# A change to a kernel

A Trainium2 kernel in Tile. Each change is traced through the code before it is run; then its result is given, and at the end why.

## The inputs

From the reference program:

~~~python
kernel_name = 'mk_seq_preln_d1_jaxref_r4_da95c1'
_drawn_inputs = setup_inputs
def setup_inputs(seed: int=0):
    np.random.seed(seed)
    _w = jnp.asarray
    def _L0_attn_setup():
        import jax, jax.numpy as jnp
        import numpy as np
        B, S, D = (4, 512, 256)
        key = jax.random.key(seed)
        k1, k2, k3, k4 = jax.random.split(key, 4)
        x = jax.random.normal(k1, (B, S, D), dtype=jnp.float32)
        Qw = jax.random.normal(k2, (D, D), dtype=jnp.float32) / 40
        Kw = jax.random.normal(k3, (D, D), dtype=jnp.float32) / 40
        Vw = jax.random.normal(k4, (D, D), dtype=jnp.float32) / 40
        return {'x': x, 'Qw': Qw, 'Kw': Kw, 'Vw': Vw}
    _L0_attn_in = _L0_attn_setup()
    def _L0_ffn_setup():
        import jax, jax.numpy as jnp
        import numpy as np
        D_IN, D_H, D_OUT = (256, 256, 256)
        D_MOE = 1024
        N_EXPERTS = 8
        TOP_K = 2
        key = jax.random.key(seed)
        ks = jax.random.split(key, 10)
        s = lambda d: 1.0 / np.sqrt(d)
        x = jax.random.normal(ks[0], (2, 512, D_IN), dtype=jnp.float32)
        W_in = jax.random.normal(ks[1], (D_IN, D_H), dtype=jnp.float32) * s(D_IN)
        b_in = jnp.zeros((D_H,), jnp.float32)
        W_gate = jax.random.normal(ks[2], (D_H, N_EXPERTS), dtype=jnp.float32) * s(D_H)
        b_gate = jnp.zeros((N_EXPERTS,), jnp.float32)
        W1 = jax.random.normal(ks[3], (N_EXPERTS, D_H, D_MOE), dtype=jnp.float32) * s(D_H)
        b1 = jnp.zeros((N_EXPERTS, D_MOE), jnp.float32)
        W2 = jax.random.normal(ks[4], (N_EXPERTS, D_MOE, D_H), dtype=jnp.float32) * s(D_MOE)
        b2 = jnp.zeros((N_EXPERTS, D_H), jnp.float32)
        W_out = jax.random.normal(ks[5], (D_H, D_OUT), dtype=jnp.float32) * s(D_H)
        b_out = jnp.zeros((D_OUT,), jnp.float32)
        return {'x': x, 'W_in': W_in, 'b_in': b_in, 'W_gate': W_gate, 'b_gate': b_gate, 'W1': W1, 'b1': b1, 'W2': W2, 'b2': b2, 'W_out': W_out, 'b_out': b_out}
    _L0_ffn_in = _L0_ffn_setup()
    _d = {'L0_attn_x': _L0_attn_in['x'], 'L0_attn_Qw': _L0_attn_in['Qw'], 'L0_attn_Kw': _L0_attn_in['Kw'], 'L0_attn_Vw': _L0_attn_in['Vw'], 'L0_ffn_W_in': _L0_ffn_in['W_in'], 'L0_ffn_b_in': _L0_ffn_in['b_in'], 'L0_ffn_W_gate': _L0_ffn_in['W_gate'], 'L0_ffn_b_gate': _L0_ffn_in['b_gate'], 'L0_ffn_W1': _L0_ffn_in['W1'], 'L0_ffn_b1': _L0_ffn_in['b1'], 'L0_ffn_W2': _L0_ffn_in['W2'], 'L0_ffn_b2': _L0_ffn_in['b2'], 'L0_ffn_W_out': _L0_ffn_in['W_out'], 'L0_ffn_b_out': _L0_ffn_in['b_out']}
    _x0 = _d['L0_attn_x']
    _d['L0_attn_x'] = jax.random.normal(jax.random.fold_in(jax.random.key(seed), 1), (1, 4096, 256), dtype=_x0.dtype)
    del _x0
    return _d
def setup_inputs(seed=0):
    import zlib
    import numpy as np
    out = dict(_drawn_inputs(seed))
    spreads = {'L0_ffn_b_in': (0.0, 0.1),
     'L0_ffn_b_gate': (0.0, 0.1),
     'L0_ffn_b1': (0.0, 0.1),
     'L0_ffn_b2': (0.0, 0.1),
     'L0_ffn_b_out': (0.0, 0.1)}
    factors = {}
    for name, (base, spread) in spreads.items():
        noise = np.random.default_rng([zlib.crc32(name.encode()), seed]).standard_normal(out[name].shape)
        drawn = base * np.exp(spread * noise) if base else spread * noise
        out[name] = jnp.asarray(drawn.astype(out[name].dtype))
    for name, factor in factors.items():
        out[name] = (out[name] * factor).astype(out[name].dtype)
    return out
~~~

## The kernel

This version passes the check below.

~~~python
from contextlib import ExitStack
from functools import partial
import concourse.bass as bass
import concourse.tile as tile
from concourse import mybir
from concourse.bass import ds, ts
from concourse.masks import make_identity, make_upper_triangular
from concourse._compat import with_exitstack
F32 = mybir.dt.float32
I32 = mybir.dt.int32
AF = mybir.ActivationFunctionType
ALU = mybir.AluOpType
AX = mybir.AxisListType
SP = mybir.EngineType.SP
P = 128
EPS = 1e-5
MASKED = -1e38
TB = 512
QB = 256
NS = 24
SB = 256
SH = 128
SQR = 64
TOPK = 2
SQ = 32
LATE = 2
USUAL = 6
CALM = 4
TURNED = (4, 2)
KT = VT = 8
@with_exitstack
def preln_attention_moe_kernel(
    ctx: ExitStack,
    tc: tile.TileContext,
    x: bass.AP,
    Qw: bass.AP,
    Kw: bass.AP,
    Vw: bass.AP,
    W_in: bass.AP,
    b_in: bass.AP,
    W_gate: bass.AP,
    b_gate: bass.AP,
    W1: bass.AP,
    b1: bass.AP,
    W2: bass.AP,
    b2: bass.AP,
    W_out: bass.AP,
    b_out: bass.AP,
    out: bass.AP,
):
    nc = tc.nc
    _, S, D = x.shape
    NE, _, FF = W1.shape
    NT = S // P
    NB = S // TB
    TPB = TB // P
    ND = D // P
    NF = FF // P
    QSCALE = 1.0 / D**0.5
    R = S + SB
    assert TOPK * LATE * TB // NE >= SB
    REST = TOPK * S - SB
    NBLK = (REST - NE * (SB - SQR)) // SB
    NHALF = (REST - NE * (SH - SQR)) // SH - NBLK * (SB // SH)
    NPAIR = ((REST - NE) // SQR + NE - (NBLK * SB + NHALF * SH) // SQR + 1) // 2
    NONE = TOPK * S
    NFULL = -((NE * (SB - 1) - TOPK * (S - LATE * TB)) // SB)
    SU = SB // P
    xs = x.rearrange("o (b t p) d -> (o b) p t d", t=TPB, p=P)
    outs = out.rearrange("o (n p) d -> (o n) p d", p=P)
    const = ctx.enter_context(tc.tile_pool(name="const", bufs=1))
    stream = ctx.enter_context(tc.tile_pool(name="stream", bufs=1))
    dram = ctx.enter_context(tc.tile_pool(name="dram", bufs=1, space=bass.MemoryType.DRAM))
    attn = ctx.enter_context(tc.tile_pool(name="attn", bufs=1))
    psum = ctx.enter_context(tc.tile_pool(name="psum", bufs=1, space=bass.MemoryType.PSUM))
    def ps_mm(name):
        return psum.tile([P, TB], F32, tag="mm", name=name, bufs=4)
    def ps_tr(name):
        return psum.tile([P, TB], F32, tag="tr", name=name, bufs=2)
    def ps_o(name):
        return psum.tile([P, TB], F32, tag="o", name=name, bufs=2)
    rows = dram.tile([TOPK * (S + P), D], F32, name="rows")
    slots = dram.tile([NE * R, 1], I32, name="slots")
    bias1 = dram.tile([NE * P, NF], F32, name="bias1")
    parts = dram.tile([TOPK * S, D], F32, name="parts")
    zeros = const.tile([P, P], F32, tag="zeros", name="zeros")
    nc.vector.memset(zeros, 0.0)
    pw = ps_mm("warm")
    for _ in range(5):
        done = nc.tensor.matmul(
            pw[:, :QB],
            lhsT=zeros,
            rhs=zeros.unsqueeze(1).to_broadcast([P, QB // P, P]),
            start=True,
            stop=True,
        )
        tc.keep_in_program_order(done)
    xb = [stream.tile([P, TPB, D], F32, tag=f"x{b}", name=f"x{b}") for b in range(NB)]
    def load_square(w, name):
        t = const.tile([P, ND, w.shape[1]], F32, tag=name, name=name)
        nc.sync.dma_start(out=t, in_=w.rearrange("(c p) e -> p c e", p=P))
        return t
    def square(name):
        return attn.tile([P, ND, D], F32, tag="sq", name=name, bufs=4)
    def load_row(v, name):
        t = const.tile([P, v.shape[0]], F32, tag=name, name=name)
        nc.sync.dma_start(out=t, in_=v.partition_broadcast(P))
        return t
    kw_sb, qw_sb = square("kw"), square("qw")
    for t, w in ((kw_sb, Kw), (qw_sb, Qw)):
        nc.scalar.dma_start(out=t, in_=w.rearrange("(c p) e -> p c e", p=P))
    for j in range(TPB):
        nc.sync.dma_start(out=xb[0][:, j, :], in_=xs[0][:, j, :])
    vw_sb = load_square(Vw, "vw")
    nc.sync.dma_start(out=xb[1], in_=xs[1])
    DG = D + NE
    win_sb = const.tile([P, ND, DG], F32, tag="win", name="win")
    nc.sync.dma_start(out=win_sb[:, :, :D], in_=W_in.rearrange("(c p) e -> p c e", p=P))
    wgate_sb = load_square(W_gate, "wgate")
    NBR = NE * NF + ND
    brows = const.tile([NBR, P], F32, tag="brows", name="brows")
    nc.sync.dma_start(out=brows[: NE * NF, :], in_=b1.rearrange("e (f p) -> (e f) p", p=P))
    nc.sync.dma_start(out=brows[NE * NF :, :], in_=b_in.rearrange("(c p) -> c p", p=P))
    for b in range(2, NB):
        nc.sync.dma_start(out=xb[b], in_=xs[b])
    wout_sb = load_square(W_out, "wout")
    bgate_bc = load_row(b_gate, "bgate")
    bin_bc = load_row(b_in, "bin")
    bout_bc = load_row(b_out, "bout")
    ident = const.tile([P, P], F32, tag="ident", name="ident")
    make_identity(nc, ident)
    mask = const.tile([P, P], F32, tag="mask", name="mask")
    nc.gpsimd.memset(mask, 0.0)
    nc.gpsimd.affine_select(
        out=mask,
        in_=mask,
        compare_op=ALU.is_ge,
        fill=MASKED,
        base=0,
        pattern=[[1, P]],
        channel_multiplier=-1,
    )
    ones = const.tile([P, P], F32, tag="ones", name="ones")
    nc.gpsimd.memset(ones, 1.0)
    half = const.tile([P, NT], F32, tag="half", name="half")
    nc.gpsimd.memset(half, -0.5)
    def prepare_biases():
        ptb = ps_tr("pbias")
        nc.tensor.transpose(ptb[:, :NBR], brows, ident[:NBR, :NBR])
        biasT = const.tile([P, NBR], F32, tag="biasT", name="biasT")
        nc.scalar.copy(biasT, ptb[:, :NBR])
        nc.sync.dma_start(
            out=bias1.rearrange("(e p) f -> p e f", p=P),
            in_=biasT[:, : NE * NF].rearrange("p (e f) -> p e f", f=NF),
        )
        winT = piece("winT", ND, D)
        for k in range(ND):
            pt = ps_tr(f"pwin{k}")
            for c in range(ND):
                nc.tensor.transpose(pt[:, ts(c, P)], win_sb[:, c, ts(k, P)], ident)
            nc.scalar.copy(winT[:, k, :], pt[:, :D])
        for c in range(ND):
            pg = ps_o(f"pwg{c}")
            for k in range(ND):
                nc.tensor.matmul(
                    pg[:, :NE],
                    lhsT=winT[:, k, ts(c, P)],
                    rhs=wgate_sb[:, k, :],
                    start=(k == 0),
                    stop=(k == ND - 1),
                )
            nc.vector.tensor_copy(win_sb[:, c, D:], pg[:, :NE])
        binc = piece("binc", ND, P)
        nc.vector.tensor_copy(
            binc, biasT[:, NE * NF :].unsqueeze(2).to_broadcast([P, ND, P])
        )
        pg = ps_o("pbg")
        for k in range(ND):
            nc.tensor.matmul(
                pg[:, :NE],
                lhsT=binc[:, k, :],
                rhs=wgate_sb[:, k, :],
                start=(k == 0),
                stop=(k == ND - 1),
            )
        nc.vector.tensor_tensor(bgate_bc, pg[:, :NE], bgate_bc, ALU.add)
    stats = ctx.enter_context(tc.tile_pool(name="stats", bufs=4))
    lns = [
        tuple(
            const.tile([P, NT, w], F32, tag=f"ln{k}{s}", name=f"ln{k}{s}")
            for s, w in (("mv", 2), ("rstd", 1), ("shift", 1))
        )
        for k in range(2)
    ]
    def ln_stats(k, t):
        st = stats.tile([P, 6], F32, tag="bn", name=f"bn{k}_{t}")
        nc.vector.bn_stats(out=st, in_=xb[t // TPB][:, t % TPB, :])
        nc.vector.bn_aggr(out=lns[k][0][:, t, :], in_=st)
    def ln_rstd(k, b):
        s = ts(b, TPB)
        mv, rstd, _ = lns[k]
        nc.gpsimd.tensor_scalar_add(rstd[:, s, 0], mv[:, s, 1], EPS)
        nc.gpsimd.tensor_tensor(rstd[:, s, 0], rstd[:, s, 0], half[:, s], ALU.pow)
    def ln_rows(k, b, fill=None):
        mv, rstd, shift = lns[k]
        z = attn.tile([P, TPB, D], F32, tag=f"z{k}", name=f"z{k}_{b}", bufs=1)
        def shifts():
            s = ts(b, TPB)
            return nc.vector.scalar_tensor_tensor(
                shift[:, s, :], mv[:, s, 0:1], -1.0, rstd[:, s, :], ALU.mult, ALU.mult
            )
        def normalize(j):
            t = b * TPB + j
            return nc.vector.tensor_scalar(
                z[:, j, :], xb[b][:, j, :], rstd[:, t, :], shift[:, t, :], ALU.mult, ALU.add
            )
        todo = [shifts] + [partial(normalize, j) for j in range(TPB)]
        if fill is None:
            for do in todo:
                do()
        else:
            fill += todo
        return z
    def turn(k, b, z, zT):
        for c in range(ND):
            pt = ps_tr(f"pz{k}_{b}_{c}")
            for j in range(TPB):
                nc.tensor.transpose(pt[:, ts(j, P)], z[:, j, ts(c, P)], ident)
            nc.vector.tensor_copy(zT[:, c, :], pt)
    def squares_todo(to, of):
        return [
            partial(nc.vector.transpose, to[ts(f, SQ)][..., ts(q, SQ)], of[ts(q, SQ)][..., ts(f, SQ)])
            for f in range(P // SQ)
            for q in range(P // SQ)
        ]
    def rows_todo(hT, h):
        return squares_todo(
            hT.rearrange("p c (u s) -> p c u s", s=P), h.rearrange("p u (c f) -> p c u f", f=P)
        )
    share = [const.tile([P, NT], F32, tag=f"share{k}", name=f"share{k}") for k in range(TOPK)]
    seen = const.tile([P, NE], F32, tag="seen0", name="seen0")
    nc.gpsimd.memset(seen, 0.0)
    def enter(b, zT, pool, behind=False):
        hr = pool.tile([P, TPB, D], F32, tag="hr", name=f"hr{b}", bufs=1)
        lg = pool.tile([P, TPB, NE], F32, tag="lg", name=f"lg{b}", bufs=2)
        for j in range(TPB):
            ph = ps_mm(f"ph{b}_{j}")
            for c in range(ND):
                done = nc.tensor.matmul(
                    ph[:, :DG],
                    lhsT=zT[:, c, ts(j, P)],
                    rhs=win_sb[:, c, :],
                    start=(c == 0),
                    stop=(c == ND - 1),
                )
                if behind:
                    tc.keep_in_program_order(done)
                    behind = False
            nc.vector.tensor_tensor(lg[:, j, :], ph[:, D:DG], bgate_bc, ALU.add)
            nc.vector.tensor_tensor(hr[:, j, :], ph[:, :D], bin_bc, ALU.add)
        for k in range(TOPK):
            put = nc.sync.dma_start(
                out=rows[ts(b, TOPK * TB), :].rearrange("(t p k) d -> p t k d", p=P, k=TOPK)[
                    :, :, k, :
                ],
                in_=hr,
            )
            if b == NB - 1:
                tc.add_to_no_dep_group("last", put.ins)
        return lg
    def route(b, lg, seen, pool, behind=False):
        def small(name, w=1):
            return pool.tile([P, TPB, w], F32, tag=name, name=f"{name}{b}", bufs=2)
        def wide(a):
            return a.to_broadcast([P, TPB, NE])
        top = [small(f"top{k}") for k in range(TOPK)]
        hot = [small(f"hot{k}", NE) for k in range(TOPK)]
        prob, best = small("prob", NE), small("best")
        nc.vector.tensor_reduce(best, lg, AX.X, ALU.max)
        nc.vector.tensor_tensor(lg, lg, wide(best), ALU.subtract)
        nc.scalar.activation(prob, lg, AF.Exp)
        left = prob
        for k in range(TOPK):
            nc.vector.tensor_reduce(top[k], left, AX.X, ALU.max)
            nc.vector.tensor_tensor(hot[k], left, wide(top[k]), ALU.is_equal)
            nc.vector.tensor_tensor(hot[k], hot[k], rank, ALU.mult)
            nc.vector.tensor_reduce(best, hot[k], AX.X, ALU.max)
            nc.vector.tensor_tensor(hot[k], hot[k], wide(best), ALU.is_equal)
            if k == 0:
                left = small("left", NE)
                nc.vector.scalar_tensor_tensor(left, hot[0], -2.0, prob, ALU.mult, ALU.add)
        both = small("both", NE)
        nc.vector.tensor_tensor(both, hot[0], hot[1], ALU.add)
        past = small("past", NE)
        nc.vector.tensor_copy(past[:, 0, :], seen)
        for j in range(1, TPB):
            nc.vector.tensor_tensor(past[:, j, :], past[:, j - 1, :], both[:, j - 1, :], ALU.add)
        now = const.tile([P, NE], F32, tag=f"seen{b + 1}", name=f"seen{b + 1}")
        nc.vector.tensor_tensor(now, past[:, TPB - 1, :], both[:, TPB - 1, :], ALU.add)
        pk = ps_o(f"pk{b}")
        pkv = pk[:, : TPB * NE]
        done = nc.tensor.matmul(
            pkv, lhsT=before, rhs=both.rearrange("p t e -> p (t e)"), start=True, stop=False
        )
        if behind:
            tc.keep_in_program_order(done)
        nc.tensor.matmul(
            pkv, lhsT=ones, rhs=past.rearrange("p t e -> p (t e)"), start=False, stop=True
        )
        place = small("place", NE)
        nc.vector.tensor_tensor(
            place, pkv.rearrange("p (t e) -> p t e", e=NE), first, ALU.add
        )
        for k in range(TOPK):
            nc.vector.tensor_tensor(hot[k], hot[k], place, ALU.mult)
            at, ati = small(f"at{k}"), pool.tile(
                [P, TPB], I32, tag=f"ati{k}", name=f"ati{k}_{b}", bufs=2
            )
            nc.vector.tensor_reduce(at, hot[k], AX.X, ALU.add)
            nc.vector.tensor_copy(ati, at[:, :, 0])
            for j in range(TPB):
                put = nc.gpsimd.indirect_dma_start(
                    out=slots,
                    out_offset=bass.IndirectOffsetOnAxis(ap=ati[:, j : j + 1], axis=0),
                    in_=assign[:, b * TPB + j, k : k + 1],
                    in_offset=None,
                )
                tc.declare_no_dep(put.ins, group="slots", reason="slots are distinct")
                tc.add_to_no_dep_group("slots", put.ins)
                if b == NB - 1:
                    tc.add_to_no_dep_group("last", put.ins)
        tot = small("tot")
        nc.vector.tensor_tensor(tot, top[0], top[1], ALU.add)
        nc.vector.reciprocal(tot, tot)
        for k in range(TOPK):
            nc.vector.tensor_tensor(
                share[k][:, ts(b, TPB)], top[k][:, :, 0], tot[:, :, 0], ALU.mult
            )
        nc.gpsimd.tensor_tensor(
            xb[b], xb[b], bout_bc.unsqueeze(1).to_broadcast([P, TPB, D]), ALU.add
        )
        return now
    def piece(name, *shape):
        return attn.tile([P, *shape], F32, tag="s", name=name, bufs=NS)
    zT = [attn.tile([P, ND, TB], F32, tag="kt", name=f"zT{b}", bufs=KT) for b in range(NB)]
    vb = [attn.tile([P, TPB, D + 1], F32, tag="v", name=f"v{b}", bufs=VT) for b in range(NB)]
    qk_sb = attn.tile([P, ND, D], F32, tag="qk", name="qk")
    qT = {}
    def prepare_scores():
        wT = {}
        for name, w in (("qwT", qw_sb), ("kwT", kw_sb)):
            wT[name] = square(name)
            pt = ps_tr(f"p{name}")
            for h in range(ND):
                for c in range(ND):
                    nc.tensor.transpose(pt[:, ts(h * ND + c, P)], w[:, c, ts(h, P)], ident)
            nc.scalar.copy(wT[name].rearrange("p h d -> p (h d)"), pt)
        for c in range(ND):
            pp = ps_mm(f"pqk{c}")
            for h in range(ND):
                done = nc.tensor.matmul(
                    pp[:, :D],
                    lhsT=wT["qwT"][:, h, ts(c, P)],
                    rhs=wT["kwT"][:, h, :],
                    start=(h == 0),
                    stop=(h == ND - 1),
                )
            nc.vector.tensor_scalar_mul(qk_sb[:, c, :], pp[:, :D], QSCALE)
        return done
    def stats0(b):
        for t in range(b * TPB, (b + 1) * TPB):
            ln_stats(0, t)
        ln_rstd(0, b)
    def project(b):
        qT[b] = attn.tile([P, ND, TB], F32, tag="qT", name=f"qT{b}", bufs=2)
        for o in range(ND):
            pp = ps_mm(f"pq{b}_{o}")
            for c in range(ND):
                nc.tensor.matmul(
                    pp,
                    lhsT=qk_sb[:, c, ts(o, P)],
                    rhs=zT[b][:, c, :],
                    start=(c == 0),
                    stop=(c == ND - 1),
                )
            done = nc.vector.tensor_copy(qT[b][:, o, :], pp)
        nc.gpsimd.memset(vb[b][:, :, D : D + 1], 1.0)
        for j in range(TPB):
            pv = ps_o(f"pv{b}_{j}")
            for c in range(ND):
                nc.tensor.matmul(
                    pv[:, :D],
                    lhsT=zT[b][:, c, ts(j, P)],
                    rhs=vw_sb[:, c, :],
                    start=(c == 0),
                    stop=(c == ND - 1),
                )
            nc.scalar.copy(vb[b][:, j, :D], pv[:, :D])
        return done
    KU = QB // P
    QPB = TB // QB
    def scores(g, fill=()):
        b, q = divmod(g, QPB)
        parts_of = max(g - 1, 1)
        ss, mx = [], None
        top = attn.tile([P, QB], F32, tag="top", name=f"top{g}", bufs=2)
        for c in range(g + 1):
            ps = ps_mm(f"ps{g}_{c}")
            s = piece(f"s{g}_{c}", KU, QB)
            ss.append(s)
            for u in range(KU):
                kt = c * KU + u
                lo = u * P if c == g else 0
                for d in range(ND):
                    nc.tensor.matmul(
                        ps[:, u * QB + lo : (u + 1) * QB],
                        lhsT=zT[kt // TPB][:, d, ts(kt % TPB, P)],
                        rhs=qT[b][:, d, q * QB + lo : (q + 1) * QB],
                        start=(d == 0),
                        stop=(d == ND - 1),
                    )
            flat = s.rearrange("p u q -> p (u q)")
            if c < g:
                nc.scalar.copy(flat, ps)
                if c == 0:
                    mx = flat
                else:
                    old = mx
                    mx = attn.tile([P, TB], F32, tag="mx", name=f"mx{g}_{c}", bufs=2)
                    done = nc.vector.tensor_tensor(mx, ps, old, ALU.max)
                    for do in fill[len(fill) * (c - 1) // parts_of : len(fill) * c // parts_of]:
                        tc.keep_in_program_order(done)
                        done = do()
                    if fill:
                        tc.keep_in_program_order(done)
                continue
            for u in range(KU):
                on = slice(u * P, (u + 1) * P)
                nc.vector.tensor_tensor(
                    s[:, u, on], ps[:, u * QB + u * P : u * QB + (u + 1) * P], mask, ALU.add
                )
                if u + 1 < KU:
                    nc.scalar.copy(s[:, u, (u + 1) * P :], ps[:, u * QB + (u + 1) * P : (u + 1) * QB])
            if mx is None:
                nc.vector.tensor_copy(top, s[:, 0, :])
            else:
                nc.vector.tensor_tensor(top, mx[:, :QB], mx[:, QB:], ALU.max)
                nc.vector.tensor_tensor(top, top, s[:, 0, :], ALU.max)
            for u in range(1, KU):
                nc.vector.tensor_tensor(
                    top[:, u * P :], top[:, u * P :], s[:, u, u * P :], ALU.max
                )
        def finish(behind=False):
            pt = ps_tr(f"pt{g}")
            for u in range(KU):
                done = nc.tensor.transpose(pt[:, ts(u, P)], top[:, ts(u, P)], ident)
                if behind:
                    tc.keep_in_program_order(done)
                    behind = False
            m = attn.tile([P, KU], F32, tag="m", name=f"m{g}", bufs=2)
            nc.vector.tensor_reduce(
                m, pt[:, :QB].rearrange("p (u k) -> p u k", k=P), AX.X, ALU.max
            )
            pm = ps_tr(f"pmax{g}")
            for u in range(KU):
                nc.tensor.transpose(pm[:, ts(u, P)], m[:, u : u + 1].to_broadcast([P, P]), ident)
            for c in range(g + 1):
                s = ss[c]
                if c < g:
                    nc.vector.tensor_tensor(
                        s, s, pm[:, :QB].unsqueeze(1).to_broadcast([P, KU, QB]), ALU.subtract
                    )
                    nc.scalar.activation(s, s, AF.Exp)
                    continue
                for u in range(KU):
                    nc.vector.tensor_tensor(
                        s[:, u, u * P :], s[:, u, u * P :], pm[:, u * P : QB], ALU.subtract
                    )
                    nc.scalar.activation(s[:, u, u * P :], s[:, u, u * P :], AF.Exp)
        return ss, finish
    def attend(g, ss, between):
        po = [ps_o(f"po{g}_{u}") for u in range(KU)]
        for c in range(g + 1):
            for k in range(KU):
                kt = c * KU + k
                for u in range(k if c == g else 0, KU):
                    nc.tensor.matmul(
                        po[u][:, : D + 1],
                        lhsT=ss[c][:, k, ts(u, P)],
                        rhs=vb[kt // TPB][:, kt % TPB, :],
                        start=(kt == 0),
                        stop=(kt == g * KU + u),
                    )
            for do in between.get(c, ()):
                do()
        for u in range(KU):
            t = g * KU + u
            rinv = attn.tile([P, 1], F32, tag="rinv", name=f"rinv{t}", bufs=4)
            nc.vector.reciprocal(rinv, po[u][:, D : D + 1])
            xt = xb[t // TPB][:, t % TPB, :]
            nc.vector.scalar_tensor_tensor(
                xt, po[u][:, :D], rinv, xt, ALU.mult, ALU.add
            )
            ln_stats(1, t)
    def plan(k, seen, n, size, spare, taken=None):
        def row8(name, dt=F32):
            return const.tile([P, NE], dt, tag=name + k, name=name + k)
        def table(name, *w, dt=F32):
            return const.tile([P, n, *w], dt, tag=name + k, name=name + k)
        def over_blocks(a):
            return a.unsqueeze(1).to_broadcast([P, n, NE])
        pn = ps_o("pn" + k)
        nc.tensor.matmul(pn[:, :NE], lhsT=ones, rhs=seen, start=True, stop=True)
        count, need = row8("count", I32), row8("need")
        nc.vector.tensor_scalar_add(count, pn[:, :NE], float(spare))
        nc.vector.tensor_single_scalar(
            count, count, size.bit_length() - 1, ALU.arith_shift_right
        )
        nc.vector.tensor_copy(need, count)
        if taken is not None:
            nc.vector.tensor_tensor(need, need, taken, ALU.subtract)
        upto, start = row8("upto"), row8("start")
        nc.vector.tensor_tensor_scan(upto, ones[:, :NE], need, 0.0, ALU.mult, ALU.add)
        nc.vector.tensor_tensor(start, upto, need, ALU.subtract)
        now = row8("now")
        nc.vector.tensor_scalar(now, start, -1.0, float(n), ALU.mult, ALU.add)
        nc.vector.tensor_scalar_max(now, now, 0.0)
        nc.vector.tensor_tensor(now, now, need, ALU.min)
        if taken is not None:
            nc.vector.tensor_tensor(now, now, taken, ALU.add)
            nc.vector.tensor_tensor(start, start, taken, ALU.subtract)
        index = blocks[:, :n].unsqueeze(2)
        grid = table("grid", NE)
        nc.vector.tensor_tensor(
            grid, over_blocks(upto), index.to_broadcast([P, n, NE]), ALU.is_le
        )
        whose, base = table("whose", 1), table("base", 1)
        nc.vector.tensor_reduce(whose, grid, AX.X, ALU.add)
        nc.vector.tensor_scalar_min(whose, whose, float(NE - 1))
        nc.vector.tensor_tensor(
            grid, over_blocks(number), whose.to_broadcast([P, n, NE]), ALU.is_equal
        )
        nc.vector.tensor_tensor(grid, grid, over_blocks(start), ALU.mult)
        nc.vector.tensor_reduce(base, grid, AX.X, ALU.add)
        nc.vector.tensor_tensor(base, index, base, ALU.subtract)
        nc.vector.tensor_scalar(base, base, float(S // size), float(size), ALU.min, ALU.mult)
        nc.vector.scalar_tensor_tensor(base, whose, float(R), base, ALU.mult, ALU.add)
        whose_i, base_i = table("whose_i", dt=I32), table("base_i", dt=I32)
        nc.vector.tensor_copy(whose_i, whose[:, :, 0])
        nc.vector.tensor_copy(base_i, base[:, :, 0])
        total = const.tile([P, 1], I32, tag="total" + k, name="total" + k)
        nc.vector.tensor_copy(total, upto[:, NE - 1 :])
        return whose_i, base_i, now, total
    def plan_late(seen, early):
        def row8(name):
            return const.tile([P, NE], F32, tag=name + "z", name=name + "z")
        def one(name, dt=F32):
            return const.tile([P, 1], dt, tag=name + "z", name=name + "z")
        counts = const.tile([P, 2, NE], F32, tag="countz", name="countz")
        nc.vector.tensor_tensor(counts[:, 0, :], seen, early, ALU.subtract)
        nc.vector.tensor_copy(counts[:, 1, :], seen)
        pn = ps_o("pnz")
        nc.tensor.matmul(
            pn[:, : 2 * NE],
            lhsT=ones,
            rhs=counts.rearrange("p t e -> p (t e)"),
            start=True,
            stop=True,
        )
        most, hot = one("most"), row8("hot")
        nc.vector.tensor_reduce(most, pn[:, :NE], AX.X, ALU.max)
        nc.vector.tensor_tensor(hot, pn[:, :NE], most.to_broadcast([P, NE]), ALU.is_equal)
        nc.vector.tensor_tensor(hot, hot, rank[:, 0, :], ALU.mult)
        nc.vector.tensor_reduce(most, hot, AX.X, ALU.max)
        nc.vector.tensor_tensor(hot, hot, most.to_broadcast([P, NE]), ALU.is_equal)
        whose, base, part = one("whose"), one("base"), row8("part")
        nc.vector.tensor_tensor(part, hot, number, ALU.mult)
        nc.vector.tensor_reduce(whose, part, AX.X, ALU.add)
        nc.vector.tensor_tensor(part, hot, pn[:, NE : 2 * NE], ALU.mult)
        nc.vector.tensor_reduce(base, part, AX.X, ALU.add)
        nc.vector.tensor_scalar_add(base, base, -float(SB))
        nc.vector.scalar_tensor_tensor(base, whose, float(R), base, ALU.mult, ALU.add)
        whose_i, base_i = one("whose_i", I32), one("base_i", I32)
        nc.vector.tensor_copy(whose_i, whose)
        nc.vector.tensor_copy(base_i, base)
        rest = row8("rest")
        nc.vector.scalar_tensor_tensor(rest, hot, -float(SU), seen, ALU.mult, ALU.add)
        return (whose_i, base_i), rest
    def take_late():
        at = nc.values_load(
            tables["z"][1][:1, :1],
            engines=[SP],
            min_val=0,
            max_val=NE * R - SB,
            skip_runtime_bounds_check_because=sure,
        )
        where = slots[ds(at, SB), :].rearrange("(p u) o -> p (u o)", u=SU)
        nc.sync.dma_start(out=late_slot, in_=where)
        put = nc.sync.dma_start(out=where, in_=none)
        tc.add_to_no_dep_group("last", put.ins)
    sure = "whose and base are clamped when they are computed"
    AHEAD = 3
    ALONE = AHEAD + 4
    tables = {}
    blocks_work = [("a", n) for n in range(NFULL)] + [("b", n) for n in range(NBLK - NFULL)]
    halves_work = [("c", m) for m in range(NHALF)]
    work, blocks_work = blocks_work[:ALONE], blocks_work[ALONE:]
    for m in range(USUAL):
        work.append(("d", m))
        for k in range((NBLK - ALONE) * (m + 1) // USUAL - (NBLK - ALONE) * m // USUAL):
            work.append(blocks_work.pop(0))
            if k < NHALF * (m + 1) // USUAL - NHALF * m // USUAL:
                work.append(halves_work.pop(0))
    work.append(("z", 0))
    more = [("d", m) for m in range(USUAL, NPAIR)]
    HOMES = (KT + VT) // 4
    def sets_of(item):
        return 2 if item[0] == "d" else 1
    def fetch_rows(item):
        k, m = item
        su = (SH if k in "cd" else SB) // P
        name = f"{k}{m}"
        if k == "z":
            return late_slot, gather_rows(item, late_slot)
        slot = const.tile([P, su], I32, tag="slot", name=f"slot_{name}", bufs=10)
        parties = sets_of(item)
        rest = P // parties
        for j in range(parties):
            at = nc.values_load(
                tables[k][1][:1, parties * m + j : parties * m + j + 1],
                engines=[SP],
                min_val=0,
                max_val=NE * R - su * rest,
                skip_runtime_bounds_check_because=sure,
            )
            get = nc.sync.dma_start(
                out=slot[ts(j, rest), :],
                in_=slots[ds(at, su * rest), :].rearrange("(p u) o -> p (u o)", u=su),
            )
            if k == "a":
                tc.declare_no_dep(
                    get.ins, group="last", reason="full blocks' slots are others"
                )
        return slot, gather_rows(item, slot)
    def gather_rows(item, slot):
        k, m = item
        name, su = f"{k}{m}", slot.shape[1]
        h = piece(f"h_{name}", su, D)
        for u in range(su):
            get = nc.gpsimd.indirect_dma_start(
                out=h[:, u, :],
                out_offset=None,
                in_=rows,
                in_offset=bass.IndirectOffsetOnAxis(ap=slot[:, u : u + 1], axis=0),
            )
            if k == "a":
                tc.declare_no_dep(get.ins, group="last", reason="full blocks' rows are others")
        return h
    used = 0
    def fetch_weights(item, homes=None):
        nonlocal used
        k, m = item
        parties = sets_of(item)
        sets, c2 = [], square(f"c2_{k}{m}")[:, 0, :]
        es = [
            nc.values_load(
                tables[k][0][:1, parties * m + j : parties * m + j + 1],
                engines=[SP],
                min_val=0,
                max_val=NE - 1,
                skip_runtime_bounds_check_because=sure,
            )
            for j in range(parties)
        ]
        if homes is None:
            homes = [(("kt", KT), ("v", VT))[(used + j) // 2 % 2] for j in range(parties)]
            used += parties
        for j, (e, (home, bufs)) in enumerate(zip(es, homes)):
            w1 = [
                attn.tile([P, FF], F32, tag=home, name=f"w1_{k}{m}_{j}_{c}", bufs=bufs)
                for c in range(ND)
            ]
            for c in range(ND):
                nc.sync.dma_start(
                    out=w1[c], in_=W1[ds(e, 1), ts(c, P), :].rearrange("o p f -> p (o f)")
                )
            c1 = const.tile([P, NF], F32, tag="c1", name=f"c1_{k}{m}_{j}", bufs=7)
            nc.sync.dma_start(out=c1, in_=bias1[ds(e * P, P), :])
            sets.append((w1, [], c1))
        for j, (e, (home, bufs)) in enumerate(zip(es, homes)):
            for c in range(2):
                w2 = attn.tile(
                    [P, NF // 2, D], F32, tag=home, name=f"w2_{k}{m}_{j}_{c}", bufs=bufs
                )
                nc.sync.dma_start(
                    out=w2,
                    in_=W2[ds(e, 1), ts(c, FF // 2), :].rearrange("o (f p) d -> p (o f) d", p=P),
                )
                sets[j][1].append(w2)
            rest = P // parties
            nc.sync.dma_start(
                out=c2[ts(j, rest), :], in_=b2[ds(e, 1), :].to_broadcast([rest, D])
            )
        return sets, c2
    steady = False
    def pin(done):
        if steady:
            tc.keep_in_program_order(done)
    def squares(to, of):
        for do in squares_todo(to, of):
            pin(do())
    def turn_rows(item, h):
        k, m = item
        su = h.shape[1]
        hT = piece(f"hT_{k}{m}", ND, su * P)
        for do in rows_todo(hT, h):
            pin(do())
        return hT
    def hidden(item, got, hT, behind=()):
        k, m = item
        _, _, sets, _ = got
        if k in "cd":
            for finish in behind:
                finish()
            return hidden_half(f"{k}{m}", sets, hT)
        w1, _, c1 = sets[0]
        mid, behind = [], list(behind)
        for f in range(NF):
            if f % 2 == 0:
                mid.append(piece(f"mid_{k}{m}_{f}", 2, SB))
            pm = ps_mm(f"pm_{k}{m}_{f}")
            for c in range(ND):
                pin(
                    nc.tensor.matmul(
                        pm[:, :SB],
                        lhsT=w1[c][:, ts(f, P)],
                        rhs=hT[:, c, :],
                        start=(c == 0),
                        stop=(c == ND - 1),
                    )
                )
            pin(
                nc.scalar.activation(
                    mid[f // 2][:, f % 2, :], pm[:, :SB], AF.Relu, bias=c1[:, f : f + 1]
                )
            )
            if f > 2:
                for finish in behind[:2]:
                    finish()
                behind = behind[2:]
        return [mid[f // 2][:, f % 2, :] for f in range(NF)], ()
    def hidden_half(name, sets, hT):
        rest = P // len(sets)
        raw = attn.tile([P, FF], F32, tag="z1T", name=f"raw_{name}", bufs=1)
        for i in range(FF // TB):
            pm = ps_mm(f"pm_{name}_{i}")
            for c in range(ND):
                for j, (w1, _, _) in enumerate(sets):
                    pin(
                        nc.tensor.matmul(
                            pm[ts(j, rest), :],
                            lhsT=hT[:, c, ts(j, rest)],
                            rhs=w1[c][:, ts(i, TB)],
                            start=(c == 0),
                            stop=(c == ND - 1),
                        )
                    )
            pin(nc.scalar.copy(raw[:, ts(i, TB)], pm))
        mid = attn.tile([P, NF, P], F32, tag="qT", name=f"mid_{name}", bufs=2)
        squares(mid, raw.rearrange("p (b f) -> p b f", f=P))
        for j, (_, _, c1) in enumerate(sets[1:], 1):
            for f in range(NF):
                on = mid[:, f, ts(j, rest)]
                pin(
                    nc.vector.tensor_scalar(on, on, c1[:, f : f + 1], 0.0, ALU.add, ALU.max)
                )
        def finish(f):
            on = mid[:, f, :rest]
            pin(nc.scalar.activation(on, on, AF.Relu, bias=sets[0][2][:, f : f + 1]))
        return [mid[:, f, :] for f in range(NF)], [partial(finish, f) for f in range(NF)]
    def contribute(item, got, mid):
        k, m = item
        slot, h, sets, c2 = got
        su = h.shape[1]
        rest = P // len(sets)
        y = attn.tile([P, su, D], F32, tag="mx" if su > 1 else "y", name=f"y_{k}{m}", bufs=2)
        for u in range(su):
            name = f"pe_{k}{m}_{u}"
            pe = ps_o(name) if u else ps_tr(name)
            for f in range(NF):
                for j, (_, w2, _) in enumerate(sets):
                    pin(
                        nc.tensor.matmul(
                            pe[ts(j, rest), :D],
                            lhsT=mid[f][:, ts(u, P)][:, ts(j, rest)],
                            rhs=w2[f // (NF // 2)][:, f % (NF // 2), :],
                            start=(f == 0),
                            stop=(f == NF - 1),
                        )
                    )
            pin(nc.vector.tensor_tensor(y[:, u, :], pe[:, :D], c2, ALU.add))
            put = nc.gpsimd.indirect_dma_start(
                out=parts,
                out_offset=bass.IndirectOffsetOnAxis(ap=slot[:, u : u + 1], axis=0),
                in_=y[:, u, :],
                in_offset=None,
                bounds_check=NONE - 1,
                oob_is_err=False,
            )
            tc.declare_no_dep(put.ins, group="parts", reason="assignments are distinct")
            tc.add_to_no_dep_group("parts", put.ins)
            if k == "z":
                tc.declare_no_dep(put.ins, group="out", reason="late tokens are others")
    stats0(0)
    ready = prepare_scores()
    first_rows = ln_rows(0, 0)
    with tc.issue_after(ready.ins):
        turn(0, 0, first_rows, zT[0])
    ready = project(0)
    with tc.issue_after(ready.ins):
        stats0(1)
    before = const.tile([P, P], F32, tag="before", name="before")
    make_upper_triangular(nc, before, 1.0, diag=False)
    rank = const.tile([P, TPB, NE], F32, tag="rank", name="rank")
    first = const.tile([P, TPB, NE], F32, tag="first", name="first")
    number = const.tile([P, NE], F32, tag="number", name="number")
    for e in range(NE):
        nc.gpsimd.memset(rank[:, :, e : e + 1], float(NE - e))
        nc.gpsimd.memset(first[:, :, e : e + 1], float(e * R))
        nc.gpsimd.memset(number[:, e : e + 1], float(e))
    none = const.tile([P, SU], I32, tag="none", name="none")
    nc.gpsimd.memset(none, NONE)
    late_slot = const.tile([P, SU], I32, tag="late_slot", name="late_slot")
    blocks = const.tile([P, NFULL], F32, tag="blocks", name="blocks")
    nc.gpsimd.iota(
        blocks, [[1, NFULL]], base=0, channel_multiplier=0, allow_small_or_imprecise_dtypes=True
    )
    assign = const.tile([P, NT, TOPK], I32, tag="assign", name="assign")
    nc.gpsimd.iota(assign, [[TOPK * P, NT], [1, TOPK]], base=0, channel_multiplier=TOPK)
    empty = attn.tile([P, NE * R // P], I32, tag="s", name="empty", bufs=NS)
    nc.gpsimd.memset(empty, NONE)
    nc.sync.dma_start(out=slots.rearrange("(p n) o -> p (n o)", p=P), in_=empty)
    zero = piece("zero", D)
    nc.gpsimd.memset(zero, 0.0)
    nc.sync.dma_start(
        out=rows[TOPK * (S - LATE * TB) :, :].rearrange("(t p) d -> p t d", p=P),
        in_=zero.unsqueeze(1).to_broadcast([P, TOPK * (LATE * TPB + 1), D]),
    )
    prepare_biases()
    row, finish = scores(0)
    finish()
    ahead = ln_rows(0, 1)
    fill, lg, got, hTs = [], None, {}, {}
    for g in range(NT // KU):
        b, q = divmod(g, QPB)
        between = {}
        nxt = None
        if g + 1 < NT // KU:
            nxt, finish = scores(g + 1, fill)
            if g < CALM:
                finish()
            else:
                between[1] = [partial(finish, True)]
        fill = []
        if q == 0 and b == NB - 1:
            early = seen
            tables["a"] = plan("a", early, NFULL, SB, 0)
            for n in range(AHEAD + 1):
                got[n] = fetch_rows(work[n])
        if q == 0 and b > 0:
            def send(behind=False):
                nonlocal lg
                lg = enter(b - 1, z1T, attn, behind)
            if b - 1 < TURNED[1]:
                turn(1, b - 1, rows1, z1T)
                send()
            else:
                between[4] = [partial(send, True)]
        if q == 0 and b == NB - 1:
            def fetch_first():
                for n in range(AHEAD):
                    got[n] += fetch_weights(work[n])
            between[5] = [fetch_first]
            weighed = AHEAD
        elif q == 0 and b + 1 < TURNED[0]:
            turn(0, b + 1, ahead, zT[b + 1])
        if q == 1 and b == NB - 1:
            def find():
                nonlocal seen
                seen = route(b - 1, lg, seen, attn, True)
            between[8] = [find]
        attend(g, row, between)
        row = nxt
        if q == 0 and b + 1 < NB:
            project(b + 1)
            if b > 0:
                seen = route(b - 1, lg, seen, attn)
        if q == 0 and b + 2 < NB:
            stats0(b + 2)
            by_dve = b + 2 >= TURNED[0]
            ahead = ln_rows(0, b + 2, fill if by_dve else None)
            if by_dve:
                fill += rows_todo(zT[b + 2], ahead)
        if q == QPB - 1:
            ln_rstd(1, b)
            z1T = attn.tile([P, ND, TB], F32, tag="z1T", name=f"z1T{b}", bufs=1)
            by_dve = TURNED[1] <= b < NB - 1
            rows1 = ln_rows(1, b, fill if by_dve else None)
            if by_dve:
                fill += rows_todo(z1T, rows1)
    HT = TPB // 2
    yps, accs = {}, {}
    def collect(b):
        for i in range(2):
            home, bufs = (("kt", KT), ("v", VT))[i]
            yp = attn.tile([P, HT, TOPK, D], F32, tag=home, name=f"yp{b}_{i}", bufs=bufs)
            part = parts[ds((b * TPB + i * HT) * P * TOPK, HT * P * TOPK), :].rearrange(
                "(t p k) d -> p t k d", p=P, k=TOPK
            )
            step = 1 if b == 0 else HT
            for j in range(0, HT, step):
                get = nc.sync.dma_start(out=yp[:, j : j + step], in_=part[:, j : j + step])
                if b < NB - LATE:
                    tc.add_to_no_dep_group("out", get.ins)
            yps[b, i] = yp
    def add_up(b):
        for i in range(2):
            acc = accs[b, i] = piece(f"acc{b}_{i}", HT, D)
            for j in range(HT):
                t = b * TPB + i * HT + j
                pin(nc.scalar.mul(acc[:, j, :], yps[b, i][:, j, 0, :], share[0][:, t : t + 1]))
                pin(
                    nc.vector.scalar_tensor_tensor(
                        acc[:, j, :],
                        yps[b, i][:, j, 1, :],
                        share[1][:, t : t + 1],
                        acc[:, j, :],
                        ALU.mult,
                        ALU.add,
                    )
                )
    def gather(b):
        pts = [ps_tr(f"pa{b}_{c}") for c in range(ND)]
        if b > 0:
            add_up(b)
        for i in range(2):
            for j in range(HT):
                for c in range(ND):
                    nc.tensor.transpose(
                        pts[c][:, ts(i * HT + j, P)], accs[b, i][:, j, ts(c, P)], ident
                    )
        aT = [piece(f"aT{b}_{c}", TB) for c in range(ND)]
        for c in range(ND):
            nc.scalar.copy(aT[c], pts[c])
        return aT
    def leave(b, aT):
        for i in range(2):
            ot = piece(f"ot{b}_{i}", HT, D)
            for j in range(HT):
                pf = ps_mm(f"pf{b}_{i}_{j}")
                for c in range(ND):
                    nc.tensor.matmul(
                        pf[:, :D],
                        lhsT=aT[c][:, ts(i * HT + j, P)],
                        rhs=wout_sb[:, c, :],
                        start=(c == 0),
                        stop=(c == ND - 1),
                    )
                t = i * HT + j
                nc.vector.tensor_tensor(ot[:, j, :], pf[:, :D], xb[b][:, t, :], ALU.add)
                if b == NB - 1:
                    nc.sync.dma_start(out=outs[b * TPB + t], in_=ot[:, j, :])
            if b < NB - 1:
                t = b * TPB + i * HT
                nc.sync.dma_start(out=outs[t : t + HT].rearrange("t p d -> p t d"), in_=ot)
    for n in range(AHEAD):
        hTs[n] = turn_rows(work[n], got[n][1])
    mid, behind = hidden(work[0], got[0], hTs.pop(0))
    for n, item in enumerate(work):
        steady = n >= AHEAD
        if n == AHEAD:
            take_late()
            quarters_left = nc.values_load(
                tables["d"][3][:1, :1],
                min_val=0,
                max_val=2 * NPAIR,
                skip_runtime_bounds_check_because="the sum of the experts' quarters",
            )
        if n + AHEAD + 1 < len(work):
            got[n + AHEAD + 1] = fetch_rows(work[n + AHEAD + 1])
        while weighed < len(work) and sum(map(sets_of, work[n : weighed + 1])) <= HOMES:
            got[weighed] += fetch_weights(
                work[weighed], [("v", VT)] if work[weighed][0] == "z" else None
            )
            weighed += 1
        following = None
        if n + 2 < len(work):
            following, behind = hidden(work[n + 1], got[n + 1], hTs.pop(n + 1), behind)
        if n == 0:
            turn(1, NB - 1, rows1, z1T)
            lg = enter(NB - 1, z1T, attn)
        if n == 1:
            seen = route(NB - 1, lg, seen, attn)
            tables["z"], seen = plan_late(seen, early)
            tables["b"] = plan("b", seen, NBLK - NFULL, SB, SQR - 1, tables["a"][2])
            def twice(k):
                taken = const.tile([P, NE], F32, tag="twice" + k, name="twice" + k)
                nc.vector.tensor_scalar_mul(taken, tables[k][2], 2.0)
                return taken
            tables["c"] = plan("c", seen, NHALF, SH, SQR - 1, twice("b"))
            tables["d"] = plan("d", seen, 2 * NPAIR, SQR, SQR - 1, twice("c"))
        if n == len(work) - 1:
            for b in range(NB - LATE):
                collect(b)
            add_up(0)
        contribute(item, got.pop(n), mid)
        if n + AHEAD < len(work):
            hTs[n + AHEAD] = turn_rows(work[n + AHEAD], got[n + AHEAD][1])
        if n == len(work) - 2:
            with tc.If(quarters_left > 2 * USUAL):
                for item in more:
                    one = fetch_rows(item) + fetch_weights(item, 2 * [("kt", KT)])
                    mid, behind = hidden(item, one, turn_rows(item, one[1]))
                    for finish in behind:
                        finish()
                    contribute(item, one, mid)
            following, behind = hidden(work[n + 1], got[n + 1], hTs.pop(n + 1))
        mid = following
    steady = False
    for b in range(NB - LATE, NB):
        collect(b)
    aT = gather(0)
    for b in range(NB):
        following = gather(b + 1) if b + 1 < NB else None
        leave(b, aT)
        aT = following
_INS = [
    "L0_attn_x", "L0_attn_Qw", "L0_attn_Kw", "L0_attn_Vw",
    "L0_ffn_W_in", "L0_ffn_b_in", "L0_ffn_W_gate", "L0_ffn_b_gate",
    "L0_ffn_W1", "L0_ffn_b1", "L0_ffn_W2", "L0_ffn_b2", "L0_ffn_W_out", "L0_ffn_b_out",
]
_OUTS = [((1, 4096, 256), "float32")]
def kernel(**inputs):
    import numpy as _np
    import concourse.bacc as _bacc
    import concourse.tile as _tile
    from concourse import mybir as _mybir
    from concourse.bass_utils import run_bass_kernel_spmd as _run
    nc = _bacc.Bacc("TRN2", target_bir_lowering=False, num_devices=1)
    arrays, args = {}, []
    for name in _INS:
        a = _np.ascontiguousarray(inputs[name])
        arrays[f"in_{name}_dram"] = a
        args.append(nc.dram_tensor(f"in_{name}_dram", a.shape, _mybir.dt.from_np(a.dtype), kind="ExternalInput").ap())
    for i, (shape, dtype) in enumerate(_OUTS):
        dt = _mybir.dt.from_np(_np.dtype(dtype))
        args.append(nc.dram_tensor(f"out_{i}_dram", shape, dt, kind="ExternalOutput").ap())
    with _tile.TileContext(nc) as tc:
        preln_attention_moe_kernel(tc, *args)
    r = _run(nc, [arrays], core_ids=[0])
    got = tuple(r.results[0][f"out_{i}_dram"] for i in range(len(_OUTS)))
    return got[0]
~~~

## The check

Each version is built for the chip and then run in the instruction-level simulator with its race detector on. The run must end, and the outputs must be finite and agree with the reference within bounds. A version can fail by a data race, a semaphore race, a deadlock, NaN or inf, wrong values, a read of memory that it has not written, or a refusal by the build. The simulator fills memory that was never written with NaN and refuses most reads of bytes that still belong to an earlier tile. Tile gives a tile its slot at its first write; tiles of one tag take their slots in the order in which the code first writes them, while other ready work may be reordered; a deadlock over slots is found when the kernel is built.

## Change 1, to the kernel above

~~~diff
--- before.py
+++ after.py
@@ -297,7 +297,7 @@
             nc.vector.tensor_tensor(past[:, j, :], past[:, j - 1, :], both[:, j - 1, :], ALU.add)
         now = const.tile([P, NE], F32, tag=f"seen{b + 1}", name=f"seen{b + 1}")
         nc.vector.tensor_tensor(now, past[:, TPB - 1, :], both[:, TPB - 1, :], ALU.add)
-        pk = ps_o(f"pk{b}")
+        pk = ps_tr(f"pk{b}") if behind else ps_o(f"pk{b}")
         pkv = pk[:, : TPB * NE]
         done = nc.tensor.matmul(
             pkv, lhsT=before, rhs=both.rearrange("p t e -> p (t e)"), start=True, stop=False
@@ -880,15 +880,13 @@
             def fetch_first():
                 for n in range(AHEAD):
                     got[n] += fetch_weights(work[n])
-            between[5] = [fetch_first]
+            def find():
+                nonlocal seen
+                seen = route(b - 1, lg, seen, attn, True)
+            between[5], between[11] = [fetch_first], [find]
             weighed = AHEAD
         elif q == 0 and b + 1 < TURNED[0]:
             turn(0, b + 1, ahead, zT[b + 1])
-        if q == 1 and b == NB - 1:
-            def find():
-                nonlocal seen
-                seen = route(b - 1, lg, seen, attn, True)
-            between[8] = [find]
         attend(g, row, between)
         row = nxt
         if q == 0 and b + 1 < NB:
~~~

### Trace

1. The diff, hunk by hunk.
 - `route`: `pk` becomes `ps_tr(...)` when `behind` is true, else `ps_o(...)`. This touches PSUM tags "tr" (2 banks) and "o" (2 banks); the shape stays [128, 512] F32.
 - Main loop: `find` is now defined at q == 0, b == NB-1, and registered as `between[11]`, beside `between[5] = [fetch_first]`. The q == 1 block with `between[8]` is gone.

2. Is the callback reached, and with which b? NT = 32 and KU = 2 give g = 0..15; NB-1 = 7, so q == 0 is g = 14. `attend(14)` runs c = 0..14, so keys 1, 4, 5 and 11 all fire. `find` is called inside that trip with b = 7, so it runs `route(6, ...)`. Blocks 0..5 are routed after `attend` at g = 2, 4, ..., 12, and block 7 at n == 1. Each block is still routed once, in order.

3. Does `early` change? `early = seen` executes before `attend(14)`, when `seen` is the tile "seen6" from `route(5)`. `find` rebinds `seen` to the separate tag "seen7". `plan("a", ...)` and `plan_late` therefore receive the same tiles, and `route(7)` starts from "seen7".

4. Who writes `lg` before `route(6)` reads it? `between[4]` holds `partial(send, True)`, since b-1 = 6 is not below TURNED[1] = 2. `send` sets `lg = enter(6, z1T, ...)` at c = 4, seven trips before 11. `z1T` for block 6 is filled by `fill`, passed to `scores(15, fill)` before `attend(14)`. With parts_of = 14 and c = 1..14 the slices cover the whole list. The writer precedes the reader.

5. Can pk6 find a "tr" bank? Prior first writes in "tr" are pt15 and pmax15, from `finish` at c = 1. pt15 is released by `tensor_reduce` into m, and pk6 can take that bank. pmax15 is released after the subtractions on the s15 tiles. The next "tr" user is pz1_7_0 at n == 0. pk6 is released by the `place` addition, which needs only `pkv` and `first`. No later "tr" tile is needed for it.

6. Does anything needed by the pk6 matmul lie after c = 11? It needs `both`, hence all four columns of lg, hence ph6_0..ph6_3. Tag "mm" has 4 banks, so ph6_3 finds one at the latest when ps15_15 and the tiles before it are released; ps15_15's results go to s15_15. Tag "s" has 24 slots: s14 uses 15, s15 uses 16, so s15_15 is number 31 and needs seven s14 pieces released, c = 0..6. The h tiles of a0..a3 are numbers 32..35, and the last needs eleven releases, c = 0..10. All these precede trip 11. The pk6 matmul thus waits only on earlier work, and attend's later matmuls need nothing from it.

7. What of the "o" banks? po14_0 and po14_1 hold both until attend ends, and pk6 no longer asks there. po15 then follows po14 directly. Its releases are the readers at the end of each `attend`.

8. Is the PSUM group sound? The first pk matmul has `start=True`, the second `start=False, stop=True`. Each tile owns a full bank, and transposes go to another, so the clearing described on the Trainium skill's PSUM page cannot reach another open group. Readers are VectorE, which may read PSUM.

9. DRAM `slots`: the slot reads for a0..a3 are coded before `attend(14)`, and the scatters of `route(6)` still come after. Is the ordering exempted? Scatters join "slots" only; membership in "last" requires b == 7. The reads skip only "last". Both write-after-read here and read-after-write for a4 onward remain tracked. The scatters sit on GpSimd, so weight loads waiting in SP's queue for vb slots do not precede them there.

10. `xb[6]` receives `bout_bc` earlier. Its statistics were taken at g = 12 and 13, and its normalization was coded in scores(15). `attend(14)` and `attend(15)` touch xb[7] only. The next reader is `leave(6)`, which wants the bias. `share` columns 24..27 are read only in the final sums.

11. Rotating tags of `route` (bufs=2) keep the sequence 5, 6, 7. lg7 is first written at n == 0, with lg6 in the other slot. No tile grows.

12. Weighing: the riskiest new access is the pk6 write in "tr" inside attend(14). pt15's `tensor_reduce` frees its bank, and step 6 finds no dependence on later work. No fault was found; the forecast is a pass, with slot scheduling the residual doubt.

Verdict before the run: it passes the check (chance of passing: 90 in 100).

### Result

The version passed the check. It also gave the right result on a Trainium2 chip.

## Why change 1 passed

A near version failed with a data race:

~~~text
RaceCondition: Single-core race (core 0)
WRITE(parts_72) without proper synchronization with prior op WRITE(parts_72) that updates DMASW6_49 to 336, but this WRITE only waited on DMASW6_49 >= 320. Both are SDMA packets (numbered per (queue, engine) ring, over the whole run, in the order their producers registered them): prior is packet #166 on SWDGE queue 0 (qPoolDynamic) engine 15; current is packet #168 on SWDGE queue 0 (qPoolDynamic) engine 0: different SDMA engines of one queue, and nothing but a waited semaphore orders packets across engines. Remedy: wait the earlier DMA's semaphore before issuing the later one, or keep every pa [cut]
[cut]
~~~

From that version to this one:

~~~diff
--- before.py
+++ after.py
@@ -298,5 +298,5 @@
         now = const.tile([P, NE], F32, tag=f"seen{b + 1}", name=f"seen{b + 1}")
         nc.vector.tensor_tensor(now, past[:, TPB - 1, :], both[:, TPB - 1, :], ALU.add)
-        pk = ps_o(f"pk{b}")
+        pk = ps_tr(f"pk{b}") if behind else ps_o(f"pk{b}")
         pkv = pk[:, : TPB * NE]
         done = nc.tensor.matmul(
@@ -888,9 +888,4 @@
         elif q == 0 and b + 1 < TURNED[0]:
             turn(0, b + 1, ahead, zT[b + 1])
-        if q == 1 and b == NB - 1:
-            def find():
-                nonlocal seen
-                seen = route(b - 1, lg, seen, attn, True)
-            between[8] = [find]
         attend(g, row, between)
         row = nxt
~~~

The change moves the routing of block 6; it could most easily have broken by routing that block twice, or not at all. Here `between[5], between[11] = [fetch_first], [find]` registers it at g = 14, and the old `between[8] = [find]` block is gone. Blocks 0 to 5 are routed in the main loop and block 7 at `n == 1`, so each block is routed once.

The near version keeps the q == 1 block. After `find` at g = 14, a second `find` at g = 15 calls `route(6, ...)` again, starting from the first call's counts. Every assignment of block 6 then gets a second entry in `slots`. Later `contribute` scatters the same `parts` row twice, while `tc.declare_no_dep(put.ins, group="parts", reason="assignments are distinct")` drops the order between the scatters. That fits the message: two WRITEs of `parts_72` on SWDGE engines 15 and 0, the later having waited only for 320 when the earlier brings the semaphore to 336. Which two blocks collide is not named; likely both hold block 6 assignments.

The deciding rule comes from the code, the promise that assignments are distinct. The message and the Trainium skill's DMA page agree that only a waited semaphore orders packets across engines.

The trace in hindsight. The forecast was right. Step 2 decided it: it counted g = 14 as the only trip and found "Each block is still routed once", exactly what the near version breaks, although the trace did not link it to the `parts` promise. The recounts hold: parts_of = 14, s15_15 is piece 31 and needs seven releases, and the last of the four h pieces is 35 and needs eleven. The pass settles the doubt in step 12 over slot scheduling for this build. Step 9's order on `slots` also fits the clean run of the race detector.

To carry over. When a callback that assigns work is moved to another loop trip, count its calls per block over all trips and confirm that the old registration is gone. Then check every `declare_no_dep` whose reason says that entries are distinct, since a second call can make that reason untrue.
